# A change to a kernel

A Trainium2 kernel in raw Bass. Each change is traced through the code before it is run; then its result is given, and at the end why.

## The kernel

This version passes the check below.

~~~python
from contextlib import ExitStack
import concourse.bass as bass
from concourse import mybir
F32 = mybir.dt.float32
F32R = mybir.dt.float32r
I32 = mybir.dt.int32
ALU = mybir.AluOpType
ACT = mybir.ActivationFunctionType
P = 128
DMA = 16
LOOKED_UP = 6
TILES_PER_TURN = 4
ROW_SLOTS = 2
GROUP = 4
QUADS = 4
ONEHOT_SLOTS = 4
def features_by_way(table_rows):
    by_size = sorted(range(len(table_rows)), key=lambda f: (table_rows[f], f))
    looked_up = sorted(by_size[:LOOKED_UP])
    return [f for f in range(len(table_rows)) if f not in looked_up], looked_up
def pair_blocks(features, chunk_rows):
    shapes = []
    def cover(first, n):
        if n <= 4:
            shapes.append((first, n - 1, first + 1, n - 1))
            return
        a = n // 2
        for j in range(0, n - a, chunk_rows // a):
            shapes.append((first, a, first + a + j, min(chunk_rows // a, n - a - j)))
        cover(first, a)
        cover(first + a, n - a)
    cover(0, features)
    shapes.sort(key=lambda b: -b[1] * b[3])
    used, blocks = [], []
    for i, n, j, m in shapes:
        fits = [c for c in range(len(used)) if used[c] + n * m <= chunk_rows]
        if not fits:
            fits = [len(used)]
            used.append(0)
        blocks.append((i, n, j, m, fits[0], used[fits[0]]))
        used[fits[0]] += n * m
    return blocks, used
def dlrm_tower(nc, x_t, ids, ids_looked, gathered, looked, w1, b1, w2, b2, w3, y_out):
    B = ids.shape[0]
    D = x_t.shape[0]
    NGATHER, NLOOK = len(gathered), len(looked)
    F = NGATHER + NLOOK
    NF = F + 1
    H1, H2 = w1.shape[1], w2.shape[1]
    N1, N2 = H1 // P, H2 // P
    TILES = B // P
    TURNS = TILES // TILES_PER_TURN
    TURN = TILES_PER_TURN * P
    HALF = 2 * P
    GROUPS = [list(range(f, min(f + GROUP, NGATHER))) for f in range(0, NGATHER, GROUP)]
    NG = len(GROUPS)
    BANK_SAMPLES = P // 2
    ROUNDS = BANK_SAMPLES // QUADS
    TABLE_P = 125
    CHUNKS = looked[0][1].shape[0] // TABLE_P
    ONEHOTS = NLOOK * CHUNKS
    assert D == P and TILES_PER_TURN == 4 and TILES % TILES_PER_TURN == 0 and NG == 5 and NLOOK == 6
    assert ROUNDS * F * 4 <= 2048 and CHUNKS == 8 and ONEHOT_SLOTS == 4
    assert all(table.shape[0] == TABLE_P * CHUNKS for _, table in looked)
    z_moves, k_rows = pair_blocks(NF, P)
    KZ = len(k_rows)
    MOVED = DMA * len(z_moves)
    with ExitStack() as ctx:
        def sb(name, shape, dt=F32):
            return ctx.enter_context(nc.sbuf_tensor(name, shape, dt))
        def psum(name, shape):
            return ctx.enter_context(nc.psum_tensor(name, shape, F32))
        def sem(name):
            return ctx.enter_context(nc.semaphore(name))
        identity = sb("identity", [P, P])
        x_sb = sb("x_sb", [P, 2, HALF])
        idx_all = sb("idx_all", [P, TILES, F], I32)
        idx = sb("idx", [P, TILES_PER_TURN, F], I32)
        rows = sb("rows", [P, ROW_SLOTS, NGATHER, D])
        emb = sb("emb", [P, TILES_PER_TURN, P, NF])
        dots = sb("dots", [P, F * HALF])
        h1 = sb("h1", [P, N1 * HALF])
        dots_ijs = [dots[first:first + F, :].rearrange("i (j s) -> i j s", s=HALF) for first in (0, 32)]
        h1_nb = h1[:, :].rearrange("p (n b) -> p n b", b=HALF)
        z = sb("z", [P, KZ, HALF])
        w1_sb = sb("w1_sb", [P, KZ + 1, H1])
        w2_sb = sb("w2_sb", [P, N1, H2])
        w3_sb = sb("w3_sb", [P, N2])
        b1_sb = sb("b1_sb", [P, N1])
        b2_sb = sb("b2_sb", [P, N2])
        h2 = sb("h2", [P, N2, HALF])
        y_sb = sb("y_sb", [1, HALF])
        table_hi = sb("table_hi", [TABLE_P, NLOOK, CHUNKS * D], F32R)
        table_lo = sb("table_lo", [TABLE_P, NLOOK, CHUNKS * D], F32R)
        ids_sb = sb("ids_sb", [P, NLOOK, TURN], I32)
        row_of = sb("row_of", [P, CHUNKS])
        onehot = sb("onehot", [TABLE_P, ONEHOT_SLOTS, TURN], F32R)
        fit = F * HALF // (CHUNKS * D)
        raw = [(dots, k) if k < fit else (h1, k - fit) for k in range(NLOOK)]
        raw = [where[0:TABLE_P, k * CHUNKS * D:(k + 1) * CHUNKS * D] for where, k in raw]
        turned = [psum(f"turned{i}", [P, 512]) for i in range(2)]
        dot_ps = [psum(f"dot_ps{i}", [P, 512]) for i in range(2)]
        looked_ps = psum("looked_ps", [P, TURN])
        h1_ps = psum("h1_ps", [P, N1, HALF])
        h2_ps = psum("h2_ps", [P, N2, HALF])
        h2_flat = h2_ps[:, :, :].rearrange("p n b -> p (n b)")
        y_ps = h1_ps[0:1, 0, :]
        weights_in = sem("weights_in")
        x_in = [sem("x_in_even"), sem("x_in_odd")]
        identity_zero = sem("identity_zero")
        identity_ready = sem("identity_ready")
        row_of_ready = sem("row_of_ready")
        idx_in = sem("idx_in")
        idx_ready = sem("idx_ready")
        rows_in = [[sem(f"rows_in{v}_{g}") for g in range(NG)] for v in range(ROW_SLOTS)]
        table_in = [sem(f"table_in{k}") for k in range(NLOOK)]
        hi_ready = sem("hi_ready")
        lo_ready = sem("lo_ready")
        ids_in = sem("ids_in")
        onehot_ready = sem("onehot_ready")
        onehot_used = sem("onehot_used")
        looked_taken = sem("looked_taken")
        pool_steps = sem("pool_steps")
        sp_steps = sem("sp_steps")
        turned_full = sem("turned_full")
        emb_act = sem("emb_act")
        emb_dve = sem("emb_dve")
        emb_x = sem("emb_x")
        dots_full = [sem(f"dots_full{k}") for k in range(2)]
        dots_act = sem("dots_act")
        dots_dve = sem("dots_dve")
        z_in = sem("z_in")
        h1_full = sem("h1_full")
        h1_ready = sem("h1_ready")
        h2_full = sem("h2_full")
        h2_ready = sem("h2_ready")
        y_full = sem("y_full")
        y_ready = sem("y_ready")
        y_stored = [sem("y_stored_even"), sem("y_stored_odd")]
        def count(value):
            return not isinstance(value, int) or value > 0
        def tiles_before(turn, u):
            return turn * TILES_PER_TURN + u
        def halves_before(turn, u):
            return turn * (TILES_PER_TURN // 2) + u // 2
        def groups_before(turn, u, g):
            return turn * (TILES_PER_TURN * NG) + (u * NG + g)
        def even_groups_before(turn, u, g):
            return turn * (TILES_PER_TURN * NG // 2) + (u * NG + g + 1) // 2
        def odd_groups_before(turn, u, g):
            return turn * (TILES_PER_TURN * NG // 2) + (u * NG + g) // 2
        def is_even(u, g):
            return (u * NG + g) % 2 == 0
        in_h2_bank = (1, 3)
        bank_before = {0: 5 - NLOOK, 1: 3 - NLOOK, 2: 0, 3: 1, 4: 2, 5: 4}
        def in_turns(eng):
            yield 0
            with eng.Fori(1, TURNS) as turn:
                yield turn
        block = ctx.enter_context(nc.Block())
        @block.sync
        def _(sp):
            def load_ids(turn):
                if count(turn):
                    sp.wait_ge(onehot_ready, turn * ONEHOTS)
                    sp.sem_inc(sp_steps, 1)
                sp.dma_start(ids_sb[:, :, :], ids_looked[:, bass.ds(turn * TURN, TURN)].partition_broadcast(P)) \
                    .then_inc(ids_in, DMA)
            def load_x(half, parity, wait=True):
                if wait:
                    sp.wait_ge(h1_full, (half - 1) * N1)
                    sp.sem_inc(sp_steps, 1)
                sp.dma_start(x_sb[:, parity, :], x_t[:, bass.ds(half * HALF, HALF)]).then_inc(x_in[parity], DMA)
            def move_pairs(half, parity):
                sp.wait_ge(dots_act, half * 2 + 2)
                sp.wait_ge(dots_dve, half * 2 + 2)
                sp.sem_inc(sp_steps, 1)
                if count(half):
                    sp.wait_ge(h1_full, half * N1)
                for i, n, j, m, chunk, row in z_moves:
                    sp.dma_start(z[row:row + n * m, chunk, :], dots_ijs[parity][i:i + n, j - 1:j - 1 + m, :]) \
                        .then_inc(z_in, DMA)
            def store_y(half, parity):
                sp.wait_ge(y_ready, half + 1)
                sp.sem_inc(sp_steps, 1)
                sp.dma_start(y_out[:, bass.ds(half * HALF, HALF)], y_sb[:, :]).then_inc(y_stored[parity], DMA)
            sp.dma_start(idx_all[:, :, :], ids.rearrange("(t p) f -> p t f", p=P)).then_inc(idx_in, DMA)
            load_ids(0)
            load_x(0, 0, wait=False)
            sp.wait_ge(hi_ready, NLOOK)
            load_x(1, 1, wait=False)
            for c, k in enumerate(k_rows):
                sp.dma_start(w1_sb[0:k, c, :], w1[c * P:c * P + k, :]).then_inc(weights_in, DMA)
            sp.dma_start(w1_sb[:, KZ, :], w1[KZ * P:KZ * P + D, :]).then_inc(weights_in, DMA)
            sp.dma_start(w2_sb[:, :, :], w2.rearrange("(c p) n -> p c n", p=P)).then_inc(weights_in, DMA)
            sp.dma_start(w3_sb[:, :], w3).then_inc(weights_in, DMA)
            sp.dma_start(b1_sb[:, :], b1).then_inc(weights_in, DMA)
            sp.dma_start(b2_sb[:, :], b2).then_inc(weights_in, DMA)
            move_pairs(0, 0)
            with sp.Fori(1, TURNS) as turn:
                load_ids(turn)
                load_x(turn * 2, 0)
                move_pairs(turn * 2 - 1, 1)
                store_y(turn * 2 - 2, 0)
                load_x(turn * 2 + 1, 1)
                store_y(turn * 2 - 1, 1)
                move_pairs(turn * 2, 0)
            move_pairs(TURNS * 2 - 1, 1)
            store_y(TURNS * 2 - 2, 0)
            store_y(TURNS * 2 - 1, 1)
            sp.wait_ge(y_stored[0], DMA * TURNS)
            sp.wait_ge(y_stored[1], DMA * TURNS)
        WEIGHTS = DMA * (KZ + 1 + 4)
        @block.gpsimd
        def _(pool):
            pool.memset(identity[:, :], 0.0).then_inc(identity_zero, 1)
            pool.wait_ge(identity_zero, 1)
            pool.affine_select(out=identity[:, :], in_=identity[:, :], compare_op=ALU.not_equal, fill=1.0,
                               base=0, pattern=[[-1, P]], channel_multiplier=1).then_inc(identity_ready, 1)
            pool.iota(row_of[:, :], pattern=[[1, CHUNKS]], base=0, channel_multiplier=CHUNKS,
                      allow_small_or_imprecise_dtypes=True).then_inc(row_of_ready, 1)
            def gather(turn, u):
                v = u % ROW_SLOTS
                pool.tensor_copy(idx[:, u, :], idx_all[:, tiles_before(turn, u), :]).then_inc(idx_ready, 1)
                pool.wait_ge(idx_ready, tiles_before(turn, u) + 1)
                pool.sem_inc(pool_steps, 1)
                for g, group in enumerate(GROUPS):
                    before = groups_before(turn, u - ROW_SLOTS, g) + 1
                    if count(before):
                        pool.wait_ge(turned_full, before)
                        pool.sem_inc(pool_steps, 1)
                    for n in group:
                        feature, table = gathered[n]
                        pool.indirect_dma_start(
                            out=rows[:, v, n, :], out_offset=None, in_=table,
                            in_offset=bass.IndirectOffsetOnAxis(ap=idx[:, u, feature:feature + 1], axis=0),
                        ).then_inc(rows_in[v][g], DMA)
            pool.wait_ge(idx_in, DMA)
            for u in range(TILES_PER_TURN):
                gather(0, u)
            with pool.Fori(1, TURNS) as turn:
                for u in range(TILES_PER_TURN):
                    gather(turn, u)
        @block.tensor
        def _(pe):
            def look_up(turn, k, chunks=range(CHUNKS)):
                bank = h2_flat if k in in_h2_bank else looked_ps[:, :]
                if chunks[0] == 0:
                    before = turn * NLOOK + (bank_before[k] + 1)
                    if count(before):
                        pe.wait_ge(looked_taken, before)
                    if not count(turn):
                        pe.wait_ge(hi_ready, k + 1)
                        pe.wait_ge(lo_ready, k + 1)
                for c in chunks:
                    slot = onehot[:, c % ONEHOT_SLOTS, :]
                    pe.wait_ge(onehot_ready, turn * ONEHOTS + (k * CHUNKS + c + 1))
                    pe.matmul(bank, table_hi[:, k, c * D:(c + 1) * D], slot, start=c == 0, stop=False)
                    pe.matmul(bank, table_lo[:, k, c * D:(c + 1) * D], slot,
                              start=False, stop=c == CHUNKS - 1).then_inc(onehot_used, 1)
            def transpose_group(turn, u, g):
                group, v = GROUPS[g], u % ROW_SLOTS
                pe.wait_ge(rows_in[v][g], halves_before(turn, u) * (DMA * len(group)) + DMA * len(group))
                if is_even(u, g):
                    bank, taken, before = turned[0], emb_act, even_groups_before(turn, u, g)
                else:
                    bank, taken, before = turned[1], emb_dve, odd_groups_before(turn, u, g)
                if count(before):
                    pe.wait_ge(taken, before)
                for n, f in enumerate(group):
                    last = pe.transpose(bank[:, n * P:(n + 1) * P], rows[:, v, f, :], identity[:, :])
                last.then_inc(turned_full, 1)
            def dot_quarter(turn, u, q):
                k = q // 2
                if q == 0:
                    pe.wait_ge(looked_taken, turn * NLOOK + NLOOK)
                    pe.wait_ge(emb_act, even_groups_before(turn, u, NG))
                    pe.wait_ge(emb_dve, odd_groups_before(turn, u, NG))
                    pe.wait_ge(emb_x, tiles_before(turn, u) + 1)
                if q % 2 == 0 and count(tiles_before(turn, u)):
                    pe.wait_ge((dots_act, dots_dve)[k], tiles_before(turn, u))
                for n in range(ROUNDS // 2 * QUADS):
                    r, a = ROUNDS // 2 * (q % 2) + n // QUADS, n % QUADS
                    s = k * BANK_SAMPLES + r * QUADS + a
                    last = pe.matmul(dot_ps[k][32 * a:32 * a + F, r * F:(r + 1) * F],
                                     emb[:, u, s, 0:F], emb[:, u, s, 1:NF], start=True, stop=True)
                if q % 2 == 1:
                    last.then_inc(dots_full[k], 1)
            def dot_tile(turn, u):
                for q in range(4):
                    dot_quarter(turn, u, q)
            def transpose_and_dot(turn, u, dots_turn, dots_u):
                for g in range(NG):
                    transpose_group(turn, u, g)
                    if g < 4 and count(dots_turn + 1):
                        dot_quarter(dots_turn, dots_u, g)
            def layer1(half, parity):
                pe.wait_ge(z_in, half * MOVED + MOVED)
                for n in range(N1):
                    for c, k in enumerate(k_rows):
                        pe.matmul(h1_ps[:, n, :], w1_sb[0:k, c, n * P:(n + 1) * P], z[0:k, c, :],
                                  start=c == 0, stop=False)
                    pe.matmul(h1_ps[:, n, :], w1_sb[:, KZ, n * P:(n + 1) * P], x_sb[:, parity, :],
                              start=False, stop=True).then_inc(h1_full, 1)
            def layer2(half):
                for n in range(N2):
                    for c in range(N1):
                        if n == 0:
                            pe.wait_ge(h1_ready, half * N1 + c + 1)
                        last = pe.matmul(h2_ps[:, n, :], w2_sb[:, c, n * P:(n + 1) * P], h1_nb[:, c, :],
                                         start=c == 0, stop=c == N1 - 1)
                    last.then_inc(h2_full, 1)
            def layer3(half):
                for c in range(N2):
                    pe.wait_ge(h2_ready, half * N2 + c + 1)
                    last = pe.matmul(y_ps, w3_sb[:, c:c + 1], h2[:, c, :], start=c == 0, stop=c == N2 - 1)
                last.then_inc(y_full, 1)
            pe.wait_ge(identity_ready, 1)
            for turn in in_turns(pe):
                transpose_and_dot(turn, 0, turn - 1, 3)
                if count(turn):
                    layer2(turn * 2 - 2)
                look_up(turn, 0)
                if count(turn):
                    layer3(turn * 2 - 2)
                look_up(turn, 1)
                look_up(turn, 2)
                for g in range(NG):
                    transpose_group(turn, 1, g)
                    if g < 4:
                        look_up(turn, 3, range(2 * g, 2 * g + 2))
                if count(turn):
                    layer1(turn * 2 - 1, 1)
                look_up(turn, 4)
                if count(turn):
                    layer2(turn * 2 - 1)
                look_up(turn, 5)
                if count(turn):
                    layer3(turn * 2 - 1)
                dot_tile(turn, 0)
                transpose_and_dot(turn, 2, turn, 1)
                transpose_and_dot(turn, 3, turn, 2)
                if not count(turn):
                    pe.wait_ge(weights_in, WEIGHTS)
                layer1(turn * 2, 0)
            dot_tile(TURNS - 1, 3)
            layer2(TURNS * 2 - 2)
            layer3(TURNS * 2 - 2)
            pe.wait_ge(y_ready, TURNS * 2 - 1)
            layer1(TURNS * 2 - 1, 1)
            layer2(TURNS * 2 - 1)
            layer3(TURNS * 2 - 1)
        def copy_group(eng, copy, turn, u, g, done):
            eng.wait_ge(turned_full, groups_before(turn, u, g) + 1)
            if g < 2:
                if count(turn):
                    eng.wait_ge(dots_full[1], tiles_before(turn - 1, u) + 1)
            group = GROUPS[g]
            source = turned[0 if is_even(u, g) else 1][:, 0:len(group) * P].rearrange("d (f s) -> d f s", s=P)
            target = emb[:, u, :, group[0]:group[-1] + 1].rearrange("d s f -> d f s")
            copy(target, source).then_inc(done, 1)
        def copy_dots(eng, copy, turn, u, k, done):
            eng.wait_ge(dots_full[k], tiles_before(turn, u) + 1)
            half = halves_before(turn, u)
            if u % 2 == 0 and count(half - 1):
                eng.wait_ge(z_in, (half - 1) * MOVED)
            first = (u % 2) * P + k * BANK_SAMPLES
            for a in range(QUADS):
                source = dot_ps[k][32 * a:32 * a + F, 0:ROUNDS * F].rearrange("i (r j) -> i j r", j=F)
                target = dots_ijs[u // 2][:, :, first + a:first + BANK_SAMPLES:QUADS]
                last = copy(target, source)
            last.then_inc(done, 1)
        @block.scalar
        def _(act):
            def copy(target, source):
                return act.activation(target, source, ACT.Copy)
            def take_looked_up(turn, k):
                act.wait_ge(onehot_used, turn * ONEHOTS + (k + 1) * CHUNKS)
                if k == 0 and count(turn):
                    act.wait_ge(dots_full[1], tiles_before(turn, 0))
                source = (h2_flat if k in in_h2_bank else looked_ps[:, :]).rearrange("d (u s) -> d u s", s=P)
                copy(emb[:, :, :, NGATHER + k], source).then_inc(looked_taken, 1)
            def copy_groups(turn, u, groups=range(NG)):
                for g in groups:
                    if is_even(u, g):
                        copy_group(act, copy, turn, u, g, emb_act)
            def copy_groups_and_dots(turn, u, dots_turn, dots_u):
                copy_groups(turn, u, range(0, 2))
                if count(dots_turn + 1):
                    copy_dots(act, copy, dots_turn, dots_u, 0, dots_act)
                copy_groups(turn, u, range(2, NG))
            def relu1(half):
                for n in range(N1):
                    act.wait_ge(h1_full, half * N1 + (n // 2 * 2 + 2))
                    act.activation(h1_nb[:, n, :], h1_ps[:, n, :], ACT.Relu,
                                   bias=b1_sb[:, n:n + 1]).then_inc(h1_ready, 1)
            def relu2(half):
                for n in range(N2):
                    act.wait_ge(h2_full, half * N2 + (n // 2 * 2 + 2))
                    act.activation(h2[:, n, :], h2_ps[:, n, :], ACT.Relu,
                                   bias=b2_sb[:, n:n + 1]).then_inc(h2_ready, 1)
            def copy_y(turn, parity):
                act.wait_ge(y_full, turn * 2 + (parity + 1))
                if count(turn + parity):
                    act.wait_ge(y_stored[1 - parity], (turn + parity) * DMA)
                act.activation(y_sb[:, :], y_ps, ACT.Copy).then_inc(y_ready, 1)
            for k, (_, table) in enumerate(looked):
                act.dma_start(raw[k], table.rearrange("(p c) d -> p (c d)", c=CHUNKS)).then_inc(table_in[k], DMA)
            for k in range(NLOOK):
                act.wait_ge(table_in[k], DMA)
                copy(table_hi[:, k, :], raw[k]).then_inc(hi_ready, 1)
            for turn in in_turns(act):
                copy_groups_and_dots(turn, 0, turn - 1, 3)
                if count(turn):
                    relu2(turn * 2 - 2)
                take_looked_up(turn, 0)
                if count(turn):
                    copy_y(turn - 1, 0)
                take_looked_up(turn, 1)
                take_looked_up(turn, 2)
                copy_groups(turn, 1)
                take_looked_up(turn, 3)
                if count(turn):
                    relu1(turn * 2 - 1)
                take_looked_up(turn, 4)
                if count(turn):
                    relu2(turn * 2 - 1)
                take_looked_up(turn, 5)
                if count(turn):
                    copy_y(turn - 1, 1)
                copy_dots(act, copy, turn, 0, 0, dots_act)
                copy_groups_and_dots(turn, 2, turn, 1)
                copy_groups_and_dots(turn, 3, turn, 2)
                if not count(turn):
                    act.wait_ge(weights_in, WEIGHTS)
                relu1(turn * 2)
            copy_dots(act, copy, TURNS - 1, 3, 0, dots_act)
            relu2(TURNS * 2 - 2)
            copy_y(TURNS - 1, 0)
            relu1(TURNS * 2 - 1)
            relu2(TURNS * 2 - 1)
            copy_y(TURNS - 1, 1)
        @block.vector
        def _(dve):
            def copy(target, source):
                return dve.tensor_copy(target, source)
            def make_onehots(turn, k, chunks):
                if k == 0 and chunks[0] == 0:
                    dve.wait_ge(ids_in, turn * DMA + DMA)
                for c in chunks:
                    n = k * CHUNKS + c
                    if not count(turn) and c == ONEHOT_SLOTS:
                        dve.wait_ge(hi_ready, k + 1)
                        dve.tensor_tensor(table_lo[:, k, :], raw[k], table_hi[:, k, :].bitcast(F32),
                                          ALU.subtract).then_inc(lo_ready, 1)
                    if count(turn * ONEHOTS + (n + 1 - ONEHOT_SLOTS)):
                        dve.wait_ge(onehot_used, turn * ONEHOTS + (n + 1 - ONEHOT_SLOTS))
                    dve.tensor_scalar(onehot[:, c % ONEHOT_SLOTS, :], ids_sb[0:TABLE_P, k, :],
                                      row_of[0:TABLE_P, c:c + 1], None, ALU.is_equal).then_inc(onehot_ready, 1)
            AHEAD, REST = range(ONEHOT_SLOTS), range(ONEHOT_SLOTS, CHUNKS)
            def copy_x(turn, u):
                dve.wait_ge(x_in[u // 2], turn * DMA + DMA)
                if count(turn):
                    dve.wait_ge(dots_full[1], tiles_before(turn - 1, u) + 1)
                copy(emb[:, u, :, F], x_sb[:, u // 2, (u % 2) * P:(u % 2 + 1) * P]).then_inc(emb_x, 1)
            def copy_groups(turn, u, groups=range(NG)):
                for g in groups:
                    if not is_even(u, g):
                        copy_group(dve, copy, turn, u, g, emb_dve)
            def copy_groups_and_dots(turn, u, dots_turn, dots_u):
                copy_groups(turn, u, range(0, 4))
                if count(dots_turn + 1):
                    copy_dots(dve, copy, dots_turn, dots_u, 1, dots_dve)
                copy_groups(turn, u, range(4, NG))
            dve.wait_ge(row_of_ready, 1)
            for turn in in_turns(dve):
                make_onehots(turn, 0, AHEAD)
                copy_groups_and_dots(turn, 0, turn - 1, 3)
                make_onehots(turn, 0, REST)
                for k in (1, 2):
                    make_onehots(turn, k, range(CHUNKS))
                make_onehots(turn, 3, AHEAD)
                for g in range(NG):
                    copy_groups(turn, 1, [g])
                    if g in (1, 2):
                        make_onehots(turn, 3, range(2 * g + 2, 2 * g + 4))
                copy_x(turn, 0)
                copy_x(turn, 1)
                make_onehots(turn, 4, range(CHUNKS))
                make_onehots(turn, 5, range(CHUNKS))
                copy_dots(dve, copy, turn, 0, 1, dots_dve)
                copy_x(turn, 2)
                copy_groups_and_dots(turn, 2, turn, 1)
                copy_x(turn, 3)
                copy_groups_and_dots(turn, 3, turn, 2)
            copy_dots(dve, copy, TURNS - 1, 3, 1, dots_dve)
def kernel(**inputs):
    import numpy as np
    import concourse.bacc as bacc
    from concourse.bass_utils import run_bass_kernel_spmd
    ids = np.asarray(inputs["ids"])
    n_samples, n_tables = ids.shape
    names = [f"tbl_{f}" for f in range(n_tables)]
    arrays = {name: np.ascontiguousarray(inputs[name]) for name in names + ["ids", "W_top2"]}
    gathered, looked_up = features_by_way([arrays[name].shape[0] for name in names])
    order = gathered + looked_up + [n_tables]
    row = {pair: n for n, pair in enumerate(zip(*np.triu_indices(n_tables + 1, k=1)))}
    blocks, used = pair_blocks(n_tables + 1, P)
    w_top1 = np.asarray(inputs["W_top1"])
    w1 = np.zeros(((len(used) + 1) * P, w_top1.shape[1]), w_top1.dtype)
    for i, n, j, m, chunk, first in blocks:
        for a in range(n):
            for b in range(m):
                if i + a < j + b:
                    pair = order[i + a], order[j + b]
                    w1[chunk * P + first + a * m + b] = w_top1[row[min(pair), max(pair)]]
    w1[len(used) * P:] = w_top1[len(row):]
    arrays["w1"] = w1
    arrays["ids_looked"] = np.ascontiguousarray(ids.T[np.array(looked_up)])
    arrays["x_t"] = np.ascontiguousarray(np.asarray(inputs["r_dense_x"]).T)
    arrays["b1"] = np.ascontiguousarray(np.asarray(inputs["b_top1"]).reshape(-1, P).T)
    arrays["b2"] = np.ascontiguousarray(np.asarray(inputs["b_top2"]).reshape(-1, P).T)
    arrays["w3"] = np.ascontiguousarray(np.asarray(inputs["W_top3"]).reshape(-1, P).T)
    arrays = {f"in_{name}": a for name, a in arrays.items()}
    nc = bacc.Bacc("TRN2", target_bir_lowering=False, num_devices=1)
    d = {name: nc.dram_tensor(name, a.shape, mybir.dt.from_np(a.dtype), kind="ExternalInput").ap()
         for name, a in arrays.items()}
    y = nc.dram_tensor("y", (1, n_samples), F32, kind="ExternalOutput").ap()
    dlrm_tower(nc, d["in_x_t"], d["in_ids"], d["in_ids_looked"], [(f, d[f"in_tbl_{f}"]) for f in gathered],
               [(f, d[f"in_tbl_{f}"]) for f in looked_up], d["in_w1"], d["in_b1"], d["in_W_top2"], d["in_b2"],
               d["in_w3"], y)
    r = run_bass_kernel_spmd(nc, [arrays], core_ids=[0])
    return np.asarray(r.results[0]["y"]).reshape(n_samples, 1)
~~~

## The check

Each version is built for the chip and then run in the instruction-level simulator with its race detector on. The run must end, and the outputs must be finite and agree with the reference within bounds. A version can fail by a data race, a semaphore race, a deadlock, NaN or inf, wrong values, a read of memory that it has not written, or a refusal by the build. The simulator fills memory that was never written with NaN and refuses most reads of bytes that still belong to an earlier tile.

## Change 1, to the kernel above

~~~diff
--- before.py
+++ after.py
@@ -8,7 +8,7 @@
 ACT = mybir.ActivationFunctionType
 P = 128
 DMA = 16
-LOOKED_UP = 6
+LOOKED_UP = 7
 TILES_PER_TURN = 4
 ROW_SLOTS = 2
 GROUP = 4
@@ -59,7 +59,7 @@
     TABLE_P = 125
     CHUNKS = looked[0][1].shape[0] // TABLE_P
     ONEHOTS = NLOOK * CHUNKS
-    assert D == P and TILES_PER_TURN == 4 and TILES % TILES_PER_TURN == 0 and NG == 5 and NLOOK == 6
+    assert D == P and TILES_PER_TURN == 4 and TILES % TILES_PER_TURN == 0 and NG == 5 and N1 == 4 and NLOOK == 7
     assert ROUNDS * F * 4 <= 2048 and CHUNKS == 8 and ONEHOT_SLOTS == 4
     assert all(table.shape[0] == TABLE_P * CHUNKS for _, table in looked)
     z_moves, k_rows = pair_blocks(NF, P)
@@ -82,7 +82,7 @@
         h1 = sb("h1", [P, N1 * HALF])
         dots_ijs = [dots[first:first + F, :].rearrange("i (j s) -> i j s", s=HALF) for first in (0, 32)]
         h1_nb = h1[:, :].rearrange("p (n b) -> p n b", b=HALF)
-        z = sb("z", [P, KZ, HALF])
+        z = sb("z", [P, 2, KZ, HALF])
         w1_sb = sb("w1_sb", [P, KZ + 1, H1])
         w2_sb = sb("w2_sb", [P, N1, H2])
         w3_sb = sb("w3_sb", [P, N2])
@@ -151,8 +151,8 @@
             return turn * (TILES_PER_TURN * NG // 2) + (u * NG + g) // 2
         def is_even(u, g):
             return (u * NG + g) % 2 == 0
-        in_h2_bank = (1, 3)
-        bank_before = {0: 5 - NLOOK, 1: 3 - NLOOK, 2: 0, 3: 1, 4: 2, 5: 4}
+        in_h2_bank = (2, 6)
+        bank_before = {0: 5 - NLOOK, 1: 0, 2: 6 - NLOOK, 3: 1, 4: 3, 5: 4, 6: 2}
         def in_turns(eng):
             yield 0
             with eng.Fori(1, TURNS) as turn:
@@ -175,10 +175,10 @@
                 sp.wait_ge(dots_act, half * 2 + 2)
                 sp.wait_ge(dots_dve, half * 2 + 2)
                 sp.sem_inc(sp_steps, 1)
-                if count(half):
-                    sp.wait_ge(h1_full, half * N1)
+                if count(half - 1):
+                    sp.wait_ge(h1_full, (half - 1) * N1)
                 for i, n, j, m, chunk, row in z_moves:
-                    sp.dma_start(z[row:row + n * m, chunk, :], dots_ijs[parity][i:i + n, j - 1:j - 1 + m, :]) \
+                    sp.dma_start(z[row:row + n * m, parity, chunk, :], dots_ijs[parity][i:i + n, j - 1:j - 1 + m, :]) \
                         .then_inc(z_in, DMA)
             def store_y(half, parity):
                 sp.wait_ge(y_ready, half + 1)
@@ -199,8 +199,8 @@
             move_pairs(0, 0)
             with sp.Fori(1, TURNS) as turn:
                 load_ids(turn)
+                move_pairs(turn * 2 - 1, 1)
                 load_x(turn * 2, 0)
-                move_pairs(turn * 2 - 1, 1)
                 store_y(turn * 2 - 2, 0)
                 load_x(turn * 2 + 1, 1)
                 store_y(turn * 2 - 1, 1)
@@ -289,16 +289,22 @@
             def dot_tile(turn, u):
                 for q in range(4):
                     dot_quarter(turn, u, q)
-            def transpose_and_dot(turn, u, dots_turn, dots_u):
+            def transpose_and_dot(turn, u, dots_u):
                 for g in range(NG):
                     transpose_group(turn, u, g)
-                    if g < 4 and count(dots_turn + 1):
-                        dot_quarter(dots_turn, dots_u, g)
-            def layer1(half, parity):
-                pe.wait_ge(z_in, half * MOVED + MOVED)
-                for n in range(N1):
+                    if g < 4:
+                        dot_quarter(turn, dots_u, g)
+            def transpose_and_look_up(turn, u, k):
+                for g in range(NG):
+                    transpose_group(turn, u, g)
+                    if g < 4:
+                        look_up(turn, k, range(2 * g, 2 * g + 2))
+            def layer1(half, parity, blocks=range(N1)):
+                if blocks[0] == 0:
+                    pe.wait_ge(z_in, half * MOVED + MOVED)
+                for n in blocks:
                     for c, k in enumerate(k_rows):
-                        pe.matmul(h1_ps[:, n, :], w1_sb[0:k, c, n * P:(n + 1) * P], z[0:k, c, :],
+                        pe.matmul(h1_ps[:, n, :], w1_sb[0:k, c, n * P:(n + 1) * P], z[0:k, parity, c, :],
                                   start=c == 0, stop=False)
                     pe.matmul(h1_ps[:, n, :], w1_sb[:, KZ, n * P:(n + 1) * P], x_sb[:, parity, :],
                               start=False, stop=True).then_inc(h1_full, 1)
@@ -317,18 +323,18 @@
                 last.then_inc(y_full, 1)
             pe.wait_ge(identity_ready, 1)
             for turn in in_turns(pe):
-                transpose_and_dot(turn, 0, turn - 1, 3)
+                for g in range(NG):
+                    transpose_group(turn, 0, g)
+                    if g < N1 and count(turn):
+                        layer1(turn * 2 - 2, 0, [g])
+                look_up(turn, 0)
                 if count(turn):
                     layer2(turn * 2 - 2)
-                look_up(turn, 0)
+                look_up(turn, 1)
                 if count(turn):
                     layer3(turn * 2 - 2)
-                look_up(turn, 1)
                 look_up(turn, 2)
-                for g in range(NG):
-                    transpose_group(turn, 1, g)
-                    if g < 4:
-                        look_up(turn, 3, range(2 * g, 2 * g + 2))
+                transpose_and_look_up(turn, 1, 3)
                 if count(turn):
                     layer1(turn * 2 - 1, 1)
                 look_up(turn, 4)
@@ -337,13 +343,14 @@
                 look_up(turn, 5)
                 if count(turn):
                     layer3(turn * 2 - 1)
+                transpose_and_look_up(turn, 2, 6)
                 dot_tile(turn, 0)
-                transpose_and_dot(turn, 2, turn, 1)
-                transpose_and_dot(turn, 3, turn, 2)
+                transpose_and_dot(turn, 3, 1)
+                dot_tile(turn, 2)
+                dot_tile(turn, 3)
                 if not count(turn):
                     pe.wait_ge(weights_in, WEIGHTS)
-                layer1(turn * 2, 0)
-            dot_tile(TURNS - 1, 3)
+            layer1(TURNS * 2 - 2, 0)
             layer2(TURNS * 2 - 2)
             layer3(TURNS * 2 - 2)
             pe.wait_ge(y_ready, TURNS * 2 - 1)
@@ -384,13 +391,8 @@
                 for g in groups:
                     if is_even(u, g):
                         copy_group(act, copy, turn, u, g, emb_act)
-            def copy_groups_and_dots(turn, u, dots_turn, dots_u):
-                copy_groups(turn, u, range(0, 2))
-                if count(dots_turn + 1):
-                    copy_dots(act, copy, dots_turn, dots_u, 0, dots_act)
-                copy_groups(turn, u, range(2, NG))
-            def relu1(half):
-                for n in range(N1):
+            def relu1(half, blocks=range(N1)):
+                for n in blocks:
                     act.wait_ge(h1_full, half * N1 + (n // 2 * 2 + 2))
                     act.activation(h1_nb[:, n, :], h1_ps[:, n, :], ACT.Relu,
                                    bias=b1_sb[:, n:n + 1]).then_inc(h1_ready, 1)
@@ -410,13 +412,18 @@
                 act.wait_ge(table_in[k], DMA)
                 copy(table_hi[:, k, :], raw[k]).then_inc(hi_ready, 1)
             for turn in in_turns(act):
-                copy_groups_and_dots(turn, 0, turn - 1, 3)
+                copy_groups(turn, 0, range(0, 3))
+                if count(turn):
+                    relu1(turn * 2 - 2, range(0, 2))
+                copy_groups(turn, 0, range(3, NG))
+                if count(turn):
+                    relu1(turn * 2 - 2, range(2, N1))
+                take_looked_up(turn, 0)
                 if count(turn):
                     relu2(turn * 2 - 2)
-                take_looked_up(turn, 0)
+                take_looked_up(turn, 1)
                 if count(turn):
                     copy_y(turn - 1, 0)
-                take_looked_up(turn, 1)
                 take_looked_up(turn, 2)
                 copy_groups(turn, 1)
                 take_looked_up(turn, 3)
@@ -428,13 +435,17 @@
                 take_looked_up(turn, 5)
                 if count(turn):
                     copy_y(turn - 1, 1)
+                copy_groups(turn, 2)
+                take_looked_up(turn, 6)
                 copy_dots(act, copy, turn, 0, 0, dots_act)
-                copy_groups_and_dots(turn, 2, turn, 1)
-                copy_groups_and_dots(turn, 3, turn, 2)
+                copy_groups(turn, 3, range(0, 2))
+                copy_dots(act, copy, turn, 1, 0, dots_act)
+                copy_groups(turn, 3, range(2, NG))
+                copy_dots(act, copy, turn, 2, 0, dots_act)
+                copy_dots(act, copy, turn, 3, 0, dots_act)
                 if not count(turn):
                     act.wait_ge(weights_in, WEIGHTS)
-                relu1(turn * 2)
-            copy_dots(act, copy, TURNS - 1, 3, 0, dots_act)
+            relu1(TURNS * 2 - 2)
             relu2(TURNS * 2 - 2)
             copy_y(TURNS - 1, 0)
             relu1(TURNS * 2 - 1)
@@ -449,7 +460,7 @@
                     dve.wait_ge(ids_in, turn * DMA + DMA)
                 for c in chunks:
                     n = k * CHUNKS + c
-                    if not count(turn) and c == ONEHOT_SLOTS:
+                    if not count(turn) and c == 0:
                         dve.wait_ge(hi_ready, k + 1)
                         dve.tensor_tensor(table_lo[:, k, :], raw[k], table_hi[:, k, :].bitcast(F32),
                                           ALU.subtract).then_inc(lo_ready, 1)
@@ -467,33 +478,33 @@
                 for g in groups:
                     if not is_even(u, g):
                         copy_group(dve, copy, turn, u, g, emb_dve)
-            def copy_groups_and_dots(turn, u, dots_turn, dots_u):
-                copy_groups(turn, u, range(0, 4))
-                if count(dots_turn + 1):
-                    copy_dots(dve, copy, dots_turn, dots_u, 1, dots_dve)
-                copy_groups(turn, u, range(4, NG))
+            def copy_groups_and_make_onehots(turn, u, k):
+                make_onehots(turn, k, AHEAD)
+                for g in range(NG):
+                    copy_groups(turn, u, [g])
+                    if g in (1, 2):
+                        make_onehots(turn, k, range(2 * g + 2, 2 * g + 4))
             dve.wait_ge(row_of_ready, 1)
             for turn in in_turns(dve):
                 make_onehots(turn, 0, AHEAD)
-                copy_groups_and_dots(turn, 0, turn - 1, 3)
+                copy_groups(turn, 0)
                 make_onehots(turn, 0, REST)
                 for k in (1, 2):
                     make_onehots(turn, k, range(CHUNKS))
-                make_onehots(turn, 3, AHEAD)
-                for g in range(NG):
-                    copy_groups(turn, 1, [g])
-                    if g in (1, 2):
-                        make_onehots(turn, 3, range(2 * g + 2, 2 * g + 4))
+                copy_groups_and_make_onehots(turn, 1, 3)
                 copy_x(turn, 0)
                 copy_x(turn, 1)
-                make_onehots(turn, 4, range(CHUNKS))
-                make_onehots(turn, 5, range(CHUNKS))
+                for k in (4, 5):
+                    make_onehots(turn, k, range(CHUNKS))
+                copy_groups_and_make_onehots(turn, 2, 6)
+                copy_x(turn, 2)
+                copy_x(turn, 3)
                 copy_dots(dve, copy, turn, 0, 1, dots_dve)
-                copy_x(turn, 2)
-                copy_groups_and_dots(turn, 2, turn, 1)
-                copy_x(turn, 3)
-                copy_groups_and_dots(turn, 3, turn, 2)
-            copy_dots(dve, copy, TURNS - 1, 3, 1, dots_dve)
+                copy_groups(turn, 3, range(0, 4))
+                copy_dots(dve, copy, turn, 1, 1, dots_dve)
+                copy_groups(turn, 3, range(4, NG))
+                copy_dots(dve, copy, turn, 2, 1, dots_dve)
+                copy_dots(dve, copy, turn, 3, 1, dots_dve)
 def kernel(**inputs):
     import numpy as np
     import concourse.bacc as bacc
~~~

### Trace

1. The diff, hunk by hunk.
 - `LOOKED_UP = 7`: NLOOK 7, so there is one gathered table fewer.
 - The assert now names `N1 == 4` and `NLOOK == 7`.
 - `z` gains a dimension of 2, indexed by parity.
 - `in_h2_bank = (2, 6)` and a new `bank_before`: `looked_ps`, `h2_ps`, `looked_taken`.
 - `move_pairs`: its `h1_full` wait moves back one half, and it writes `z[..., parity, ...]` with `z_in`.
 - SP loop: `move_pairs(turn * 2 - 1, 1)` now stands before `load_x`.
 - PE helpers: `transpose_and_look_up`, and `layer1` with `blocks`.
 - PE loop: layer1 of an even half moves into the next turn's tile 0 transposes, look-up 6 joins tile 2, and all four dot tiles end the turn.
 - ACT: `relu1` by blocks; order of takes, `relu2`, `copy_y` and dots.
 - DVE: `table_lo` at `c == 0`; onehots for table 6; order of `copy_x` and dots.

2. Shapes. The table count is not printed; the passing asserts (NG 5, NLOOK 6, `ROUNDS * F * 4 <= 2048`) fit F = 26, used below. Then NGATHER = 19 and the last group holds 3. Waits use `DMA * len(group)` and copies use `len(group) * P`, so a short group is consistent. Whether the seventh table has 1000 rows is not printed.

3. Staging. `fit` = 26*256 // 1024 = 6, so `raw[6]` is `h1[0:125, 0:1024]`, exactly h1's 4*256 columns. It is read by ACT for `table_hi` and by DVE in `make_onehots(0, 6, ...)`. The first `relu1` is in turn 1, behind h1_full, which PE produces after `lo_ready >= 7`. The reads of `raw` in `dots` likewise precede `copy_dots`, since dot 0 follows look-up 6. Closed.

4. Space, bytes per partition, KZ = 3 by packing blocks 117+9, 65+49+12 and the rest.
 - identity 512, x_sb 2048, idx 416, rows 19456, emb 55296, dots 26624, h1 4096, z 6144: 114592.
 - w1 8192, w2 4096, small weights 32, h2 2048, y 1024: 129984.
 - tables 57344, ids_sb 14336, row_of 32, onehot 8192: 209888.
 - idx_all adds 104 per tile.
 
 Against the about 208 KiB the Trainium skill's SBUF page calls usable, up to about 28 tiles fit. B is not printed, so this stays a small open risk.

5. Look-up banks. `looked_ps` serves k = 0, 1, 3, 4, 5 and waits for 7t-1, 7t+1, 7t+2, 7t+4, 7t+5 takes: the count after each previous user. `h2_flat` serves 2 and 6, waiting for 7t and 7t+3. Both are right. `layer2(2t-2)` follows dots that waited for 7 takes of the last turn. `layer2(2t-1)` follows look-up 4's wait for 7t+4, which covers take 2. Look-ups 2 and 6 follow a `layer3` that waited for every `h2_ready`. No bank fault here.

6. Does layer1 overwrite y in `h1_ps` too early? `layer1(2t-1)` follows transposition g=3 of tile 1, which waits for `emb_act` at 10t+4, namely ACT's copy of (1, 1), issued after `copy_y(t-1, 0)` on a FIFO engine. `layer1(2t-2)` follows the last turn's dots, which waited for take 6, after `copy_y(t-2, 1)`. Closed.

7. Deadlock in turn start: ACT copies groups 0 and 2, then wants h1_full for blocks 0 and 1; PE issues those at g=0 and g=1, before g=2. Group 4 needs only group 2's copy. In tile 3, DVE's dots copy stands after groups 0 and 2 and before 4; PE's g=4 needs only group 2. No cycle. SP: `move_pairs(2t-1)` needs dots of turn t-1 and `layer1(2t-3)`, both past; `load_x(2t)` needs `layer1(2t-2)`, early in turn t; `copy_x(2)` needs `layer1(2t-1)`, ahead of tile 2 on PE. It proceeds.

8. x_sb and z reuse. `load_x(2t, 0)` waits for h1_full (2t-1)*4, after layer1(2t-2) read parity 0. `move_pairs(half)` writes `z[:, parity]`, last read by layer1(half-2); the wait `(half - 1) * N1` means halves through half-2 are done. The data slots are sound.

9. Does one semaphore `z_in` still suffice for two z slots? Before, `move_pairs(half)` waited `h1_full >= half * N1`; layer1(half-1) had itself waited `z_in >= half * MOVED`. So every DMA of half-1 had landed before half's were issued. That ordering goes with the changed line.

10. First trip by hand. SP runs `move_pairs(0, 0)`, each DMA adding 16 to z_in as its engines finish. Then turn 1: `load_ids(1)` waits for onehot_ready 56. `move_pairs(1, 1)` waits for dots_act 4 and dots_dve 4, and for `h1_full >= 0`, which always holds. Do the dots copies wait for move 0? `copy_dots` for u=2 in turn 0 has half 1 and `count(0)` is false, so no wait. So nothing requires move 0 to have landed. Both batches may be in flight on z_in.

11. The waiter: PE's `layer1(0, 0, [0])` in turn 1 waits `z_in >= MOVED`. That total can be reached by some increments of move 1 while a DMA of move 0 is unfinished. A middle trip repeats it: half 2t-1's dots copies wait only `z_in >= (2t-2) * MOVED`, covering moves through 2t-3, not 2t-2; h1_full (2t-2)*4 also covers only layer1(2t-3). The last turn is alike.

12. Could queue order close it, both batches being issued by SP? The Trainium skill's DMA page says completion is not FIFO per issuing engine, and that two DMAs in flight sharing a semaphore let a later one's early increments fill the earlier one's count. It asks for one semaphore per in-flight slot. Here `x_in` and `rows_in` are split by slot and `y_stored` by parity, while `z_in` is a single semaphore. The suspicion stands.

13. Weighing: banks, staging, slots and progress hold. The space and seventh-table questions rest on unprinted inputs. What is shown by the lines is that `wait_ge(z_in, MOVED)` can be met by different increments, on every turn from the first. The race detector should report that wait as a semaphore race, ahead of any stale z value it might cause.

Verdict before the run: it fails with a semaphore race (chance of passing: 8 in 100).

### Result

The version failed with a semaphore race.

~~~text
SemaphoreRace: SP (I-114) increments semaphore 141:z_in from 256 to 272 and is not ordered after PE (I-1713)'s wait for it >= 256, which can be met by SP (I-68) (incremented it to 16), SP (I-69) (incremented it to 32), SP (I-70) (incremented it to 48), SP (I-71) (incremented it to 64), SP (I-72) (incremented it to 80), SP (I-73) (incremented it to 96), SP (I-74) (incremented it to 112), SP (I-75) (incremented it to 128), SP (I-76) (incremented it to 144), SP (I-77) (incremented it to 160), SP (I-78) (incremented it to 176), SP (I-79) (incremented it to 192), SP (I-80) (incremented it to 208), SP (I-81) (incremented it to 224), SP (I-82) (incremented it to 240), SP (I-83) (incremented it to 256) and also by SP (I-69) (incremented it to 32), SP (I-70) (incremented it to 48), SP (I-71) (incremented it to 64), SP (I-72) (incremented it to 80), SP (I-73) (incremented it to 96), SP (I-74) (inc
~~~

## Trying a fix

Steps 9 to 12 found this. SP (I-114), 256 to 272, is move 1's first DMA; PE (I-1713)'s wait for 256 is `layer1` of half 0, meant for I-68 to I-83. The cut message's second list omits I-68. Each `z` slot needs its own semaphore.

~~~diff
--- before.py
+++ after.py
@@ -130,5 +130,5 @@
         dots_act = sem("dots_act")
         dots_dve = sem("dots_dve")
-        z_in = sem("z_in")
+        z_in = [sem("z_in_even"), sem("z_in_odd")]
         h1_full = sem("h1_full")
         h1_ready = sem("h1_ready")
@@ -180,5 +180,5 @@
                 for i, n, j, m, chunk, row in z_moves:
                     sp.dma_start(z[row:row + n * m, parity, chunk, :], dots_ijs[parity][i:i + n, j - 1:j - 1 + m, :]) \
-                        .then_inc(z_in, DMA)
+                        .then_inc(z_in[parity], DMA)
             def store_y(half, parity):
                 sp.wait_ge(y_ready, half + 1)
@@ -302,5 +302,5 @@
             def layer1(half, parity, blocks=range(N1)):
                 if blocks[0] == 0:
-                    pe.wait_ge(z_in, half * MOVED + MOVED)
+                    pe.wait_ge(z_in[parity], (half - parity) * (MOVED // 2) + MOVED)
                 for n in blocks:
                     for c, k in enumerate(k_rows):
@@ -369,7 +369,6 @@
         def copy_dots(eng, copy, turn, u, k, done):
             eng.wait_ge(dots_full[k], tiles_before(turn, u) + 1)
-            half = halves_before(turn, u)
-            if u % 2 == 0 and count(half - 1):
-                eng.wait_ge(z_in, (half - 1) * MOVED)
+            if u % 2 == 0 and count(turn):
+                eng.wait_ge(z_in[u // 2], turn * MOVED)
             first = (u % 2) * P + k * BANK_SAMPLES
             for a in range(QUADS):
~~~

On one parity, the next batch waits for `h1_full` through half-2 and for both dots copies, so its increments follow every wait on the earlier batch. `layer1` of half 2t or 2t+1 asks for (t+1) * MOVED, and the copies in turn t ask for t * MOVED. The risks are a miscount, register arithmetic on `half - parity`, or a hidden fault; the traced orders of banks and slots make these small. Chance of passing: 90 in 100.

The patched version passed the check.

The pass bears out the per-slot counts and the register arithmetic on `half - parity`. The patch cures the fault and adds no extra order; both z slots and the relaxed `h1_full` wait stay, so no overlap of the change is given up. The split of the semaphore and the new wait in `copy_dots` were tested only together, so neither is proven alone. The patched version was not run on a chip.

## Why change 1 failed

The rule that decides is the check's own: where DMAs raise a semaphore, a DMA's increment that a `>=` wait did not count has to be ordered after that wait or after the increments it counted. Before the change `sp.wait_ge(h1_full, half * N1)` gave that order, because `layer1(half-1)` had already waited for its own batch, so at most one batch was in flight on `z_in`. A chip could thus read unlanded z (not run).

The trace in hindsight. The forecast of the trace was right. Steps 9 to 12 decided it: the removed ordering, the wait for `h1_full >= 0`, the missing turn-0 wait in `copy_dots`, and completion that is not FIFO. Step 13 is false in "on every turn from the first": turn 0 runs no `layer1`, and `layer1` waits for the total MOVED for half 0 alone, in turn 1; for later even halves it waits for larger totals. Step 2's F = 26 was a guess, and step 4's sum rests on it; `pair_blocks(27, 128)` gives 16 blocks, matching the message's 16 DMAs, but `pair_blocks(25, 128)` and `pair_blocks(26, 128)` give 16 too, so the match does not prove F. The failing run got past the build, which settles the doubts about space and the seventh table's rows, and the patched version passed with both unchanged.

To carry over. When a DMA destination is double-buffered and the issuing wait is relaxed by one batch, check whether the completion semaphore can now count two batches in flight, and whether any wait on it needs the earlier batch to have landed while the later one may already be adding to the count.
